# A change to a kernel

A Trainium2 kernel in raw Bass. Each change is traced through the code before it is run; then its result is given, and at the end why.

## The inputs

From the reference program:

~~~python
kernel_name = 'mk_vit_tower_d1_tok_img256_r4_34f72c'
~~~

The reference program's inputs, by name, type and shape:

~~~text
x: float32 [16, 1, 128, 512]
L0_tok_W: float32 [64, 64]
L0_tok_b: float32 [64]
L0_tok_pos_embed: float32 [1, 1024, 64]
L0_attn_Wk: float32 [64, 64]
L0_attn_bk: float32 [64]
L0_attn_Wq: float32 [64, 64]
L0_attn_bq: float32 [64]
L0_attn_Wv: float32 [64, 64]
L0_attn_bv: float32 [64]
L0_attn_Wr: float32 [64, 64]
L0_attn_br: float32 [64]
L0_ffn_gate_w: float32 [64, 16]
L0_ffn_gate_b: float32 [16]
L0_ffn_w1: float32 [16, 64, 128]
L0_ffn_w2: float32 [16, 64, 128]
L0_ffn_w3: float32 [16, 128, 64]
~~~

## The kernel

This version passes the check below. Parts that the changes do not touch are left out, as marked.

~~~python
from collections import namedtuple
from contextlib import ExitStack
import concourse.bass as bass
from concourse import mybir
F32 = mybir.dt.float32
F32R = mybir.dt.float32r
BF16 = mybir.dt.bfloat16
U32 = mybir.dt.uint32
ACT = mybir.ActivationFunctionType
ALU = mybir.AluOpType
AX_X = mybir.AxisListType.X
P = 128
IMAGES, MELS, FRAMES = 16, 128, 512
PATCH = 8
E = 64
TOKENS = (MELS // PATCH) * (FRAMES // PATCH)
HEAD = 8
HEADS2 = P // HEAD
EXPERTS, HIDDEN = 16, 128
EPS = 1e-5
PAIRS = IMAGES // 2
BLOCKS = TOKENS // P
COLS = 2 * BLOCKS
PIECE = 3
# ... lines 25 to 31 stand in the diff
GROUPS_ALL = START[PAIRS]
TILES = GROUP * max(GROUPS)
assert GROUP * min(GROUPS) * P >= 2 * 2 * TOKENS + (EXPERTS - 1) * (P - 1)
assert PIECES <= P and TILES >= (COLS * PIECES + EXPERTS * (TILE_PIECES - 1)) // TILE_PIECES
SLOTS = TILES * R
SPARE = -(-SLOTS // (PIECE * PIECES))
DRAM_PIECES = (SPARE + COLS) * PIECES
BOTH = 512
assert PIECE * PIECES <= BOTH and SLOTS * BOTH < 2 ** 23 and (SPARE + COLS) * PIECE < 256
ROUTE_RING = 3
MIXW = E + 1
ATT = ((0, 3), (3, 6), (6, 8))
BIG = 3.0e38
# ... lines 45 to 75 stand in the diff
ALONG = {4: ("att_ps_ready", 6), 8: ("k_ps_ready", 3), 12: ("logits_ps_ready", 2)}
APART = PAIRS - 2
SPAN = SUMS[-1][-1] + STORED + 1
def step_of(m, k):
    return BEGUN[m] + k - (AHEAD if m == 1 and k < 4 else 1 if m == 2 and k < 1 else 0)
# ... lines 81 to 86 left out
def nth(m):
    return sum(n < m for n in PIECED)
# ... lines 89 to 96 left out
def vit_kernel(nc, x, tok_w, tok_b, pos, wk, bk, wq, bq, wv, bv, wr, br, gate_w, gate_b, w1, w2, w3, out):
    xi_dram = nc.dram_tensor("xi_scratch", (2, 2, TOKENS, E), F32, kind="Internal").ap()
    pieces_dram = [nc.dram_tensor(f"rows_scratch{n}", (DRAM_PIECES, PIECE * 2 * E), F32, kind="Internal").ap() for n in range(3)]
    rows_dram = [d.rearrange("c (i e) -> (c i) e", i=PIECE)[0:SLOTS, :] for d in pieces_dram]
    y_dram = [nc.dram_tensor(f"y_scratch{n}", (SLOTS, E), F32, kind="Internal").ap() for n in range(3)]
    with ExitStack() as ctx:
        def sb(name, shape, dt=F32):
            return ctx.enter_context(nc.sbuf_tensor(name, shape, dt))
        def bank(name, width=512):
            return ctx.enter_context(nc.psum_tensor(name, [P, width], F32))
        def sem(name):
            return ctx.enter_context(nc.semaphore(name))
        ident = sb("ident", [P, P])
# ... lines 110 to 120 left out
        piece_id = sb("piece_id", [P, 1])
# ... lines 122 to 124 left out
        to_piece = sb("to_piece", [P, 2, 2, COLS, EXPERTS], BF16)
# ... lines 126 to 128 left out
        tiles_to_piece = sb("tiles_to_piece", [EXPERTS + 1, COLS, EXPERTS], BF16)
# ... lines 130 to 155 left out
        x_cols0 = sb("x_cols0", [P, PATCH, P])
        squares = sb("squares", [P, 2 * BLOCKS * E])
# ... lines 158 to 164 left out
        base0 = sb("base0", [P, BLOCKS, 2, E])
# ... lines 166 to 189 left out
        ssq2 = sb("ssq2", [P, COLS])
# ... lines 191 to 194 left out
        logits = sb("logits", [P, COLS, EXPERTS])
# ... lines 196 to 201 left out
        odds = sb("odds", [P, COLS])
# ... lines 203 to 206 left out
        tiles = sb("tiles", [EXPERTS, 1])
        tiles_all = sb("tiles_all", [EXPERTS + 1, P], BF16)
# ... lines 209 to 211 left out
        counted_all = sb("counted_all", [P, 2, P], BF16)
        ends = sb("ends", [EXPERTS, 1])
        past = sb("past", [EXPERTS, TILES])
        owner = [sb(f"owner{n}", [1, TILES], U32) for n in range(3)]
# ... lines 216 to 224 left out
        place_f = sb("place_f", [P, 2, COLS])
        both, slot_u = slots_u[:, 0].bitcast(U32), slots_u[:, 1].bitcast(U32)
# ... lines 227 to 233 stand in the diff
        rows_all = sb("rows_all", [P, 3, GROUP, 2, E])
        rows = [rows_all[:, n] for n in range(3)]
# ... lines 236 to 241 left out
        hid = [hid_all[:, n] for n in range(2)]
        hidT_all = sb("hidT_all", [P, 2, GROUP * P])
# ... lines 244 to 252 stand in the diff
        hx = (hx0[:, :], hid_all[:, :, :, :].rearrange("p n j h -> p (n j h)"))
        sums = sb("sums", [P, 4, TOKENS])
        w12_in = sums[:, :, :].rearrange("p a (e n h) -> p (a e) n h", n=2, h=HIDDEN)
        def rows_of(place):
            return place.rearrange("p (t b e) -> p t b e", b=2, e=E)
        y_of = [[rows_of(sums[:, r, :]), rows_of(place)] for r, place in enumerate((hx0[:, :], kexp[:, :]))]
# ... lines 259 to 263 left out
        turn_ps = bank("turn_ps")
        h_ps = bank("h_ps", 1024)
        hidT_ps = bank("hidT_ps")
        y_ps = bank("y_ps")
        wide_ps = bank("wide_ps", 1024)
        side_ps = bank("side_ps")
        wides, sides = (wide_ps, h_ps), (side_ps, hidT_ps)
        names = """const_ready tok_in_done tok_spread_done tok_turned tok_centered w_patch_done pos_loaded pos_done
# ... lines 272 to 282 left out
            piece_from_ready based route_gated gates_ps_ready gates_turned y_ps_summed
            rowsT_ps_ready rowsT_ready h_done tanh_done twice_done hid_done hidT_ps_ready hidT_ready y_done y_ready
            part_ready gated_ready result_ready""".split()
        S = {n: sem(n) for n in names}
        xi_stored = [sem(f"xi_stored{b}") for b in range(2)]
# ... lines 288 to 294 stand in the diff
        rows_zeroed = [sem(f"rows_zeroed{n}") for n in range(3)]
        block = ctx.enter_context(nc.Block())
# ... lines 297 to 304 left out
        def sums_at(s):
            for m in range(PAIRS):
                for q in range(QUARTERS):
                    if s == SUMS[m][q]:
                        yield m, q
# ... lines 310 to 316 stand in the diff
                eng.wait_ge(S[name], count)
        def wait_on(eng, signal, count):
            if count > 0:
                eng.wait_ge(signal, count)
# ... lines 321 to 324 left out
        def part_of(m, n):
            t0, t1 = ATT[n]
            wide, side = wides[second(m)], sides[second(m)]
            src = (wide[:, 0:512], wide[:, 512:1024], side[:, :])[n]
# ... lines 329 to 339 stand in the diff
        def x_half(m, b, par):
            return x[2 * m + b, 0].rearrange("(t i2) f -> t i2 f", i2=2 * PATCH)[:, par * PATCH:(par + 1) * PATCH, :]
        @block.sync
        def _(sp):
            def small(dst, src, signal="small_in"):
                sp.dma_start(dst, src).then_inc(S[signal], 16)
            def load_x(m):
                wait(sp, "x_turned", used(m))
# ... lines 348 to 437 left out
        def _(pool):
# ... lines 439 to 448 left out
            ready(gp.affine_select(out=ident[:, :], in_=ident[:, :], compare_op=ALU.not_equal, fill=1.0,
                                   base=0, pattern=[[-1, P]], channel_multiplier=1))
            hm = head_mask[:, :].rearrange("p (g j) -> p g j", j=HEAD)
            ready(gp.affine_select(out=hm, in_=hm, compare_op=ALU.is_ge, fill=0.0,
                                   base=0, pattern=[[-HEAD, HEADS2], [0, HEAD]], channel_multiplier=1))
            bm = block_mask[:, :]
            ready(gp.affine_select(out=image_mask[:, 0:1], in_=image_mask[:, 0:1], compare_op=ALU.is_ge, fill=0.0,
                                   base=E - 1, pattern=[[0, 1]], channel_multiplier=-1))
            ready(gp.affine_select(out=image_mask[:, 1:2], in_=image_mask[:, 1:2], compare_op=ALU.is_ge, fill=0.0,
                                   base=-E, pattern=[[0, 1]], channel_multiplier=1))
            pool.wait_ge(S["const_ready"], 9)
            ready(gp.affine_select(out=hm, in_=hm, compare_op=ALU.is_ge, fill=0.0,
                                   base=HEAD - 1, pattern=[[HEAD, HEADS2], [0, HEAD]], channel_multiplier=-1))
# ... lines 462 to 465 left out
            ready(gp.affine_select(out=before_f, in_=ones[:, :], compare_op=ALU.is_ge, fill=0.0,
                                   base=-1, pattern=[[1, P]], channel_multiplier=-1))
            ready(gp.affine_select(out=upto[:, :], in_=ones[0:EXPERTS, 0:EXPERTS], compare_op=ALU.is_ge, fill=0.0,
                                   base=0, pattern=[[1, EXPERTS]], channel_multiplier=-1))
            def sort_consts():
# ... lines 471 to 485 left out
                for n in range(2):
                    step(gp.affine_select(out=in_col[:, n], in_=in_col[:, n], compare_op=ALU.is_ge, fill=0.0,
                                          base=-n * P, pattern=[[EXPERTS, COLS], [1, EXPERTS]], channel_multiplier=-1))
                    step(gp.affine_select(out=at_col[:, n], in_=at_col[:, n], compare_op=ALU.not_equal, fill=1.0,
                                          base=n * P, pattern=[[-EXPERTS, COLS], [-1, EXPERTS]], channel_multiplier=1))
                step(gp.affine_select(out=tiles_f[0], in_=tiles_f[0], compare_op=ALU.is_ge, fill=0.0,
                                      base=-1, pattern=[[0, COLS], [1, EXPERTS]], channel_multiplier=-1))
                step(gp.affine_select(out=tiles_f[1], in_=tiles_f[1], compare_op=ALU.not_equal, fill=float(TILE_PIECES),
                                      base=0, pattern=[[0, COLS], [-1, EXPERTS]], channel_multiplier=1))
                pool.wait_ge(S["same_expert_ready"], 1)
                for n in range(2):
                    step(gp.affine_select(out=before_cols[:, n], in_=same_expert[:, :].unsqueeze(1).broadcast_to([P, COLS, EXPERTS]),
                                          compare_op=ALU.is_ge, fill=0.0,
                                          base=-1 - n * P, pattern=[[EXPERTS, COLS], [0, EXPERTS]], channel_multiplier=-1))
                stepped()
                last = EXPERTS - 1
# ... lines 502 to 509 left out
                step(gp.affine_select(out=tiles_f[1][:, :, last], in_=tiles_f[1][:, :, last], compare_op=ALU.is_ge, fill=-float(TILE_PIECES),
                                      base=-EXPERTS, pattern=[[0, COLS]], channel_multiplier=1))
# ... lines 512 to 514 left out
                step(gp.affine_select(out=tiles_f[1][:, :, last], in_=tiles_f[1][:, :, last], compare_op=ALU.not_equal, fill=0.0,
                                      base=-last, pattern=[[0, COLS]], channel_multiplier=1))
# ... lines 517 to 530 left out
            def scatter_place(m):
                if m >= 3:
                    wait(pool, "rowsT_ps_ready", START[m - 2])
                else:
# ... lines 535 to 545 stand in the diff
                    wait(pool, "place_ready", m + 1)
                    wait(pool, "z_split", m + 1)
# ... lines 548 to 554 left out
            def gather(m, j):
# ... lines 556 to 563 left out
                if j == 0 and apart(m):
                    wait(pool, "att_ps_ready", 3 * PAIRS)
# ... lines 566 to 568 left out
            def gather_pieces(m, j):
# ... lines 570 to 576 left out
                gp.indirect_dma_start(y_pieces[j][0:PIECES, :], None, y_dram[m % 3].rearrange("(c i) e -> c (i e)", i=PIECE),
                                      bass.IndirectOffsetOnAxis(ap=piece_from[0:PIECES, j:j + 1], axis=0)).then_inc(gathered[0][q], 16)
# ... lines 579 to 590 left out
            for s in range(SPAN):
                if 0 <= s - LAG < GROUPS_ALL:
                    wait(pool, "rowsT_ps_ready", min(s - LAG + 2, GROUPS_ALL))
                for half in (2 * s - 1, 2 * s):
                    for m, j in routes_at(half):
                        scatter_pieces(m, j)
# ... lines 597 to 603 stand in the diff
        @block.scalar
        def _(act):
            sc = nc.scalar
            def turn_x(m):
                wait_on(act, x_loaded[second(m)], 64 if m < 2 else 64 * m)
                wait(act, "mean_ps_ready", used(m))
                sc.activation(x_cols[second(m)].rearrange("p j (r f) -> p r f j", r=2),
                              x_in[second(m)].rearrange("p r (f j) -> p r f j", j=PATCH), ACT.Copy).then_inc(S["x_turned"], 1)
            def attend(m, k):
                plan, wide_ps = PLANS[m], wides[second(m)]
                if k == plan.kexp:
# ... lines 615 to 617 left out
                    sc.activation(kexp[:, :], wide_ps[:, :], ACT.Exp, bias=kshift[:, 0:1], accum_out=ksum[:, 0:1]).then_inc(S["k_exp"], 1)
                if k == plan.squares:
                    wait(act, "logits_ps_ready", used(m))
# ... lines 621 to 666 left out
            def turn(g):
# ... lines 668 to 670 left out
                sc.activation(rowsT[g % 2][:, 0:GROUP * w], turn_ps[:, 0:GROUP * w], ACT.Copy).then_inc(S["rowsT_ready"], 1)
# ... lines 672 to 681 left out
            def copy_hidT(g):
                wait(act, "hidT_ps_ready", g + 1)
                if g == 0:
                    act.wait_ge(S["h2_ready"], 3 * 2)
                wait(act, "y_done", g - 1)
                w = width(pair_of(g)[0])
                sc.activation(hidT[g % 2][:, 0:GROUP * w], hidT_ps[:, 0:GROUP * w], ACT.Copy).then_inc(S["hidT_ready"], 1)
            def copy_y(g):
                wait(act, "y_done", g + 1)
                wait_on(act, y_stored[g % 2], 16 * (g // 2))
# ... lines 692 to 709 stand in the diff
                before = summed_there(m)
                if before >= 0:
                    wait(act, "gated_ready", QUARTERS * before + q + 1)
                if n and q == 0:
                    for b in range(2):
                        act.wait_ge(xi_stored[b], 16 * PAIRS)
# ... lines 716 to 725 left out
            for s in range(SPAN):
# ... lines 727 to 730 left out
                    copy_y(g - 3)
                for m, k in steps_at(s):
# ... lines 733 to 744 stand in the diff
                    if step_of(m, 0) - 1 == s:
                        turn_x(m)
# ... lines 747 to 753 stand in the diff
            ve = nc.vector
            def setup_first():
# ... lines 756 to 761 left out
                ve.tensor_reduce(tok_mean[:, :], src, AX_X, ALU.add).then_inc(S["tok_centered"], 1)
# ... lines 763 to 786 left out
            def setup_rest():
                count = [0]
# ... lines 789 to 811 left out
                for d in range(2):
                    half = slice(d * E, (d + 1) * E)
# ... lines 814 to 857 left out
            def attend(m, k):
                plan, wide_ps, side_ps = PLANS[m], wides[second(m)], sides[second(m)]
# ... lines 860 to 925 left out
                        ve.tensor_tensor(h2[m % RING][:, blocks], src[:, :, :, 0:E], base[second(m)][:, blocks], ALU.add).then_inc(S["h2_ready"], 1)
# ... lines 927 to 946 left out
                if k == plan.count:
                    if m in PIECED:
                        count(m)
                    else:
# ... lines 951 to 956 stand in the diff
                    find_owners(m)
            def pick(m):
                wait(dve, "logits_ps_ready", m + 1)
                ve.tensor_tensor(logits[:, :, :], sides[second(m)][:, 0:COLS * EXPERTS].rearrange("p (j e) -> p j e", e=EXPERTS),
                                 gate_bias[:, :].unsqueeze(1).broadcast_to([P, COLS, EXPERTS]), ALU.add).then_inc(S["logits_ready"], 1)
                wait(dve, "logits_ready", m + 1)
                wait(dve, "weights_done", WEIGHTS)
                wait(dve, "place_summed", 2 * m)
                wait(dve, "moved_ready", nth(m))
                for r in range(2):
                    n = 10 * m + 5 * r
                    src = (logits, others)[r]
                    ve.tensor_reduce(top[r][:, :], src[:, :, :], AX_X, ALU.max).then_inc(S["picked"], 1)
# ... lines 970 to 1000 left out
            def count(m):
# ... lines 1002 to 1010 left out
                for n in range(2):
                    ve.tensor_scalar(counted_all[:, n, :], ones[:, :], counted[:, n:n + 1], None, ALU.mult).then_inc(S["counted_spread"], 1)
            def count_tiles(m):
                if m in PIECED:
                    wait(dve, "total_ps_ready", nth(m) + 1)
                else:
                    wait(dve, "rank_ps_ready", m - nth(m) + 1)
                wait(dve, "tiles_spread", m)
                each = TILE_PIECES if m in PIECED else P
                ve.tensor_scalar(filled[:, :], sides[second(m)][0:EXPERTS, 258:259], 1.0 / each, 0.5 - 0.5 / each,
                                 ALU.mult, ALU.add).then_inc(S["tiles_ready"], 1)
                wait(dve, "tiles_ready", 3 * m + 1)
                ve.tensor_scalar(rounded[:, :], filled[:, :], MAGIC, None, ALU.add).then_inc(S["tiles_ready"], 1)
                wait(dve, "tiles_ready", 3 * m + 2)
                ve.tensor_scalar(tiles[:, :], rounded[:, :], MAGIC, None, ALU.subtract).then_inc(S["tiles_ready"], 1)
                wait(dve, "tiles_ready", 3 * m + 3)
                wait(dve, "base_ps_ready", m)
                ve.tensor_scalar(tiles_all[0:EXPERTS, :], ones[0:EXPERTS, :], tiles[:, 0:1], None, ALU.mult).then_inc(S["tiles_spread"], 1)
            def find_past(m):
                ve.tensor_copy(ends[:, :], sides[second(m)][0:EXPERTS, 259:260]).then_inc(S["ends_ready"], 1)
# ... lines 1031 to 1043 stand in the diff
                    wait(dve, "ranked", 2 * m + r + 1)
                    wait(dve, "place_ready", m)
                    wait(dve, "both_ready", nth(m))
                    ve.tensor_reduce(place_f[:, r, :], placed[r][:, :, :], AX_X, ALU.add).then_inc(S["place_summed"], 1)
                wait(dve, "place_summed", 2 * m + 2)
# ... lines 1049 to 1052 left out
                if m in PIECED:
                    ve.tensor_scalar(place[m % RING][:, :, :], both[:, :, :], BOTH.bit_length() - 1, None,
                                     ALU.logical_shift_right).then_inc(S["place_ready"], 1)
                else:
# ... lines 1057 to 1079 stand in the diff
                    i = COLS * nth(m) + j
                    wait(dve, "slot_ready", nth(m) + 1)
                    wait(dve, "piece_ps_ready", i - ROUTE_RING + 1)
                    ve.tensor_scalar(route[i % ROUTE_RING][:, :, :], slot_id[:, :, :], slot[:, 0, j:j + 1], None,
                                     ALU.is_equal).then_inc(S["route_begun"], 1)
                for j in js:
                    i = COLS * nth(m) + j
                    wait(dve, "route_begun", i + 1)
                    ve.scalar_tensor_tensor(route[i % ROUTE_RING][:, :, :], slot_id[:, :, :], slot[:, 1, j:j + 1],
                                            route[i % ROUTE_RING][:, :, :].bitcast(F32), ALU.is_equal, ALU.add).then_inc(S["route_ready"], 1)
            def find_gates(j):
                n = (PAIRS - 1) % RING
                if j == 0:
                    wait(dve, "gates_ready", PAIRS)
                    h = h2[n][:, :, :, :].rearrange("p t b e -> p (t b) e")
                    wait(dve, "squared2", PAIRS)
                    ve.tensor_tensor(h, h, mean_all[n][:, :, :].rearrange("p t b -> p (t b)").unsqueeze(2).broadcast_to([P, COLS, E]),
                                     ALU.add).then_inc(S["based"], 1)
# ... lines 1098 to 1129 left out
            def sum_up(m, q):
# ... lines 1131 to 1140 left out
                ve.tensor_tensor(result[i][:, blocks], result[i][:, blocks], h2[n][:, blocks], ALU.add).then_inc(S["result_ready"], 1)
# ... lines 1142 to 1146 left out
            for s in range(SPAN):
# ... lines 1148 to 1156 left out
                for m, k in steps_at(s):
                    attend(m, k + 0.5)
# ... lines 1159 to 1165 stand in the diff
                if 0 <= s - GATES < COLS:
                    find_gates(s - GATES)
        @block.tensor
        def _(pe):
# ... lines 1170 to 1183 left out
            def embed(m, quarter):
                wide_ps = wides[second(m)]
# ... lines 1186 to 1190 left out
                for j in range(quarter * PATCH // 4, (quarter + 1) * PATCH // 4):
                    for b in range(2):
                        half = slice(b * E, (b + 1) * E)
# ... lines 1194 to 1217 left out
            def attend(m, k):
                plan, wide_ps, side_ps = PLANS[m], wides[second(m)], sides[second(m)]
# ... lines 1220 to 1258 left out
                if k == plan.logits:
                    wait(pe, "zT_ready", m + 1)
# ... lines 1261 to 1263 left out
                    mm.then_inc(S["logits_ps_ready"], 1)
                slots = side_ps[:, 0:COLS * EXPERTS]
                if k == plan.base and m in PIECED:
                    wait(pe, "counted_spread", 2 * nth(m) + 2)
                    wait(pe, "sort_consts_ready", 1)
                    wait(pe, "same_expert_ready", 2)
                    for n in range(2):
                        te.matmul(side_ps[0:EXPERTS, 258:259], same_expert_b[:, :], counted_all[:, n, 0:1], start=(n == 0), stop=(n == 1))
                    for n in range(2):
                        te.matmul(side_ps[0:PIECES, 312:328], counted_all[:, n, 0:PIECES], to_first[:, n, :], start=(n == 0), stop=(n == 1))
                    for n in range(2):
                        te.matmul(slots, before_b[:, n, :], hot_b[:, :, :].rearrange("p j e -> p (j e)"), start=(n == 0), stop=False)
# ... lines 1276 to 1290 stand in the diff
                    te.matmul(slots, tiles_all[0:EXPERTS, :], tiles_to_rows[:, :, :].rearrange("q j e -> q (j e)"), start=False, stop=True)
                    te.matmul(side_ps[0:EXPERTS, 259:260], upto[:, :], tiles[:, :], start=True, stop=True).then_inc(S["base_ps_ready"], 1)
                if k == plan.owner:
                    wait(pe, "past_ready", m + 1)
                    wait(pe, "ranked", 2 * m + 2)
                    te.matmul(side_ps[0:1, 260:260 + TILES], ones[0:EXPERTS, 0:1], past[:, :], start=True, stop=True).then_inc(S["owner_ps_ready"], 1)
# ... lines 1297 to 1319 left out
                if k == plan.rank and m not in PIECED:
                    wait(pe, "hot_sum_ready", m - nth(m) + 1)
# ... lines 1322 to 1327 left out
                if k == plan.zturn:
                    wait(pe, "z_ready", m + 1)
                    wait(pe, "mean_ready", 3 * m + 3)
                    for t in range(BLOCKS):
# ... lines 1332 to 1353 stand in the diff
                    wait(pe, "gates_turned", COLS)
                    wait(pe, "rowsT_ready", GROUPS_ALL)
                    wait(pe, "hidT_ready", GROUPS_ALL)
                    wait(pe, "hid_done", 2 * GROUPS_ALL)
                wait_on(pe, gathered[0][q], 16 * 2 * COLS // QUARTERS * (gathers(m) - 1) + 16 * COLS // QUARTERS)
# ... lines 1359 to 1371 stand in the diff
            def load_owners(g):
                m, i = pair_of(g)
                wait(pe, "owner_ready", m + 1)
                _, experts[g] = nc.values_load_multi_w_load_instructions(owner[m % 3][0:1, i * GROUP:(i + 1) * GROUP], engines=[te.engine],
                                                                         min_val=0, max_val=EXPERTS - 1,
                                                                         skip_runtime_bounds_check_because="a count of experts, held to EXPERTS - 1 by find_owners")
            def project_in(g):
                m, i = pair_of(g)
                w = width(m)
                if g == 0:
                    load_owners(0)
                    pe.wait_ge(S["experts_ready"], 4)
                    pe.wait_ge(S["zT_ready"], 2)
                wait(pe, "rowsT_ready", g + 1)
                for i, half in enumerate(HALVES):
                    wait(pe, "hid_done", 2 * g + i - 1)
                    for j in range(half.start, half.stop):
                        for w12, first in ((w_hi, True), (w_lo, False)):
                            mm = te.matmul(h_ps[0:w, j * 256:(j + 1) * 256], rowsT[g % 2][:, j * w:(j + 1) * w],
                                           w12[:, bass.ds(experts[g][j], 1), :, :].rearrange("d a n h -> d (a n h)"), start=first, stop=not first)
# ... lines 1392 to 1394 left out
            def turn_hidden(g):
# ... lines 1396 to 1401 stand in the diff
                    mm = te.transpose(hidT_ps[:, j * w:(j + 1) * w], hid[g % 2][0:w, j, :], ident[0:w, 0:w])
                mm.then_inc(S["hidT_ps_ready"], 1)
            def project_out(g):
                w = width(pair_of(g)[0])
                wait(pe, "hidT_ready", g + 1)
# ... lines 1407 to 1412 left out
            for s in range(SPAN):
                if s == XI_OUT:
                    setup_rest()
# ... lines 1416 to 1427 stand in the diff
                    project_out(g - 2)
# ... lines 1429 to 1441 stand in the diff
        "L0_ffn_w1", "L0_ffn_w2", "L0_ffn_w3"]
# ... lines 1443 to 1456 left out
~~~

## The check

Each version is built for the chip and then run in the instruction-level simulator with its race detector on. The run must end, and the outputs must be finite and agree with the reference within bounds. A version can fail by a data race, a semaphore race, a deadlock, NaN or inf, wrong values, a read of memory that it has not written, or a refusal by the build. The simulator fills memory that was never written with NaN and refuses most reads of bytes that still belong to an earlier tile. The race detector takes semaphore waits and drains, with what follows from them, as order. Queue order serves between TensorE's matmuls and transposes, except in the row-tile case below; on another engine it does not order a compute instruction's write after an earlier compute instruction's read, whatever the distance. It also counts as data races, when nothing orders them, two engines on one PSUM bank and 32-partition quadrant, reads included; two matmuls from different row tiles of one tiling mode into one bank and quadrant; and two Pool instructions in which different Q7 cores both read or both write the same 16 partitions, the cores being counted from each operand's start partition. A wait on an engine's compute instruction covers its earlier compute instructions. Most reads of SBUF or PSUM bytes last written under another tensor's name are refused, padding included.

## Change 1, to the kernel above

~~~diff
--- before.py
+++ after.py
@@ -25,7 +25,7 @@
 PIECES = (2 * P + EXPERTS * (PIECE - 1)) // PIECE
 TILE_PIECES = P // PIECE
 R = TILE_PIECES * PIECE
-PIECED = (7,)
+PIECED = (6, 7)
 GROUP = 4
 GROUPS = tuple(13 if m in PIECED else 12 for m in range(PAIRS))
 START = tuple(sum(GROUPS[:m]) for m in range(PAIRS + 1))
@@ -45,31 +45,32 @@
 ROOT = E ** -0.5
 MAGIC = float(2 ** 23)
 Plan = namedtuple("Plan", """embed squares normed bases mean means keys kmax kexp kturn queries values qexp qsum context scales mix
-    qturn mixed attend added squares2 ssq2 normed2 zturn zparts logits pick rank odds count base tiles bases2 ends owner""")
+    qturn mixed attend added squares2 ssq2 normed2 zturn zparts logits pick rank odds count base tiles bases2 moves ends owner""")
 FIRST = Plan(embed=(0.75, 1, 1.5, 2), squares=2.5, normed=2.5, bases=3.5, mean=5.5, means=5.5, keys=4.5, kmax=4.5, kexp=5, kturn=5,
              queries=(6, 6.5, 7, 7.5), values=(6.5, 6.5, 7.5, 7.5), qexp=7.5, qsum=8, context=8, scales=8.5, mix=8.5, qturn=9, mixed=9.5,
              attend=10, added=10.5, squares2=10.5, ssq2=11, normed2=11.5, zturn=12.5, zparts=12.5, logits=13, pick=13.5,
-             rank=15, odds=15, count=15, base=15.5, tiles=None, bases2=None, ends=15.5, owner=16)
+             rank=15, odds=15, count=15, base=15.5, tiles=None, bases2=None, moves=None, ends=15.5, owner=16)
 LATER = Plan(embed=(1, 1.5, 2, 2), squares=2.5, normed=2.5, bases=3.5, mean=6.5, means=6.5, keys=5, kmax=5.5, kexp=6, kturn=6,
              queries=(7, 7.5, 8, 8.5), values=(7.5, 7.5, 8.5, 8.5), qexp=8.5, qsum=9, context=9, scales=9.5, mix=10, qturn=10, mixed=10.5,
              attend=11, added=11.5, squares2=11.5, ssq2=12, normed2=12.5, zturn=13.5, zparts=13.5, logits=14, pick=14.5,
-             rank=16, odds=15.5, count=16.5, base=17, tiles=None, bases2=None, ends=17.5, owner=18)
+             rank=16, odds=15.5, count=16.5, base=17, tiles=None, bases2=None, moves=None, ends=17.5, owner=18)
 AT_ONCE = FIRST._replace(zturn=12, logits=12.5, pick=12.5, rank=13, count=13, odds=14.5, base=13.5, ends=13.5, owner=14)
 PLANS = (AT_ONCE._replace(mean=3.5), AT_ONCE._replace(mean=2.5), FIRST,
-         LATER, LATER, LATER, LATER, LATER._replace(tiles=17.5, bases2=18, ends=18.5, owner=19))
+         LATER, LATER, LATER, LATER._replace(tiles=17.5, bases2=18.75, moves=19, ends=19.5, owner=20),
+         LATER._replace(mean=8, means=8.5, tiles=17.5, bases2=18, moves=18.5, ends=18.5, owner=19))
 XI_OUT, HX_IN, X_NEXT = 2, 3, 4
 LAST_STEP = 20
 BEGUN = (0, 6, 13, 26, 39, 52, 65, 78)
 AHEAD = 4
 LAG = 23
-ROUTES = (None, None, None, None, None, None, None, 196)
-GATES = 105
+ROUTES = {6: (169, 1), 7: (196, 2)}
+GATES = 106
 SPREAD = (6, 7, 7, 6)
 EVEN, GROUPS_NEXT = 4, 13
-SCATTER = (16, 22, 28, 44, 59, 72, 85, None)
-GATHER = (38, 51, 65, 78, 91, 102, 111, 123)
-SUMS = ([[43 + 14 * m + q for q in range(4)] for m in range(5)]
-        + [[112, 113, 114, 115], [121, 122, 122, 123], [124, 125, 126, 127]])
+SCATTER = (16, 22, 28, 44, 59, 72, None, None)
+GATHER = (38, 51, 65, 78, 86, 98, 111, 124)
+SUMS = ([[43 + 14 * m + q for q in range(4)] for m in range(4)]
+        + [[94, 95, 96, 97], [107, 108, 109, 110], [122, 123, 123, 124], [125, 126, 127, 128]])
 STORED = 2
 QUARTERS = 4
 WARM = 6
@@ -227,7 +228,7 @@
         place = [sb(f"place{n}", [P, 2, COLS], U32) for n in range(RING)]
         slot, moved = slots_f[:, 0:2], slots_f[:, 2]
         moves = placed[0]
-        piece_at = sb("piece_at", [P, COLS], U32)
+        piece_at = [sb(f"piece_at{n}", [P, COLS], U32) for n in range(2)]
         piece_from = sb("piece_from", [P, COLS], U32)
         gated_route = [sb(f"gated_route{n}", [P, PIECE, PIECES]) for n in range(4)]
         route = [sb(f"route{n}", [P, PIECE, PIECES], F32R) for n in range(ROUTE_RING)]
@@ -244,9 +245,10 @@
         hidT = [hidT_all[:, n] for n in range(2)]
         one = PIECE * 2 * E
         flat = (w_patch[:, :, :, :].rearrange("p j t e -> p (j t e)"), x_in0[:, :, :].rearrange("p r f -> p (r f)"),
-                x_cols0[:, :, :].rearrange("p j c -> p (j c)"), squares[:, :])
-        pieces = [place[:, n * one:(n + 1) * one] for place, count in zip(flat, (10, 2, 2, 2)) for n in range(count)]
-        assert len(pieces) == COLS and one == PIECE * P
+                x_cols0[:, :, :].rearrange("p j c -> p (j c)"))
+        pieces = [[place[:, n * one:(n + 1) * one] for place, count in zip(flat + (last,), (10, 2, 2, 2)) for n in range(count)]
+                  for last in (base0[:, :, :, :].rearrange("p t b e -> p (t b e)"), squares[:, :])]
+        assert len(pieces[0]) == COLS and one == PIECE * P
         x_in = (x_in0[:, :, :], twice_y[:, :].rearrange("p (r f) -> p r f", r=2))
         x_cols = (x_cols0[:, :, :], rows_all[:, 0:2].rearrange("p n j a e -> p (n j a e)").rearrange("p (j c) -> p j c", c=P))
         base = (base0[:, :, :, :], hidT_all[:, :, :].rearrange("p n (t b e) -> p (n t) b e", b=2, e=E))
@@ -288,7 +290,7 @@
         x_loaded = [sem(f"x_loaded{n}") for n in range(2)]
         result_out = [sem(f"result_out{n}") for n in range(2)]
         scattered = [sem(f"scattered{n}") for n in range(3)]
-        pieces_out = sem("pieces_out")
+        pieces_out = [sem(f"pieces_out{n}") for n in range(len(PIECED))]
         rows_in = [sem(f"rows_in{n}") for n in range(3)]
         y_stored = [sem(f"y_stored{n}") for n in range(2)]
         gathered = [[sem(f"gathered{n}_{q}") for q in range(QUARTERS)] for n in range(2)]
@@ -310,7 +312,7 @@
         def routes_at(half):
             for m in PIECED:
                 for j in range(COLS):
-                    if ROUTES[m] + j // 2 == half:
+                    if ROUTES[m][0] + j // ROUTES[m][1] == half:
                         yield m, j
         def wait(eng, name, count):
             if count > 0:
@@ -329,11 +331,13 @@
             return slice(t0, t1), src[:, 0:(t1 - t0) * 2 * MIXW].rearrange("p (t b e) -> p t b e", b=2, e=MIXW)
         def wait_scattered(eng, m):
             if m in PIECED:
-                eng.wait_ge(pieces_out, 16 * COLS)
+                eng.wait_ge(pieces_out[nth(m)], 16 * COLS)
             else:
                 eng.wait_ge(scattered[m % 3], 16 * 2 * COLS * sum(n % 3 == m % 3 and n not in PIECED for n in range(m + 1)))
-        def piece_place(j):
-            return wide_ps[:, j % 2 * 512:(j % 2 + 1) * 512]
+        def in_between(m):
+            return m < PAIRS - 1
+        def piece_place(m, j):
+            return (turn_ps, hidT_ps)[j % 2][:, :] if in_between(m) else wide_ps[:, j % 2 * 512:(j % 2 + 1) * 512]
         def quarter_place(q):
             return (turn_ps[:, 0:COLS * E // QUARTERS], hidT_ps[:, 0:COLS * E // QUARTERS],
                     h_ps[:, 0:COLS * E // QUARTERS], h_ps[:, 512:512 + COLS * E // QUARTERS])[q]
@@ -535,11 +539,11 @@
                     pool.wait_ge(rows_zeroed[m % 3], 16)
             def scatter_pieces(m, j):
                 if j == 0:
-                    wait(pool, "piece_at_ready", 1)
+                    wait(pool, "piece_at_ready", nth(m) + 1)
                     scatter_place(m)
-                wait(pool, "piece_ready", j + 1)
-                gp.indirect_dma_start(pieces_dram[m % 3], bass.IndirectOffsetOnAxis(ap=piece_at[0:PIECES, j:j + 1], axis=0),
-                                      pieces[j][0:PIECES, :], None).then_inc(pieces_out, 16)
+                wait(pool, "piece_ready", COLS * nth(m) + j + 1)
+                gp.indirect_dma_start(pieces_dram[m % 3], bass.IndirectOffsetOnAxis(ap=piece_at[nth(m)][0:PIECES, j:j + 1], axis=0),
+                                      pieces[nth(m)][j][0:PIECES, :], None).then_inc(pieces_out[nth(m)], 16)
             def scatter(m, j):
                 n = m % 3
                 if j == 0:
@@ -597,7 +601,7 @@
                 for m, j in scatters_at(s):
                     scatter(m, j)
                 for m, j in gathers_at(s):
-                    if m in PIECED:
+                    if m == PAIRS - 1:
                         gather_pieces(m, j)
                     else:
                         gather(m, j)
@@ -692,18 +696,23 @@
                 w = width(pair_of(g)[0])
                 sc.activation(y[g % 2][0:w].rearrange("p j e -> p (j e)"), y_ps[0:w, 0:GROUP * E], ACT.Copy).then_inc(S["y_ready"], 1)
             def take_piece(m, j):
-                wait(act, "piece_ps_ready", j + 1)
-                if j == 0:
+                wait(act, "piece_ps_ready", COLS * nth(m) + j + 1)
+                if j == 0 and nth(m) == 0:
                     wait(act, "emb_ps_ready", 2 * PAIRS)
+                    wait(act, "x_turned", PAIRS)
+                elif j == 0:
+                    wait_scattered(act, PIECED[0])
+                    wait(act, "logits_ps_ready", PAIRS)
+                if j == COLS - 4:
                     wait(act, "mean_ps_ready", PAIRS)
-                    wait(act, "x_turned", PAIRS)
-                    wait(act, "logits_ps_ready", PAIRS)
-                sc.activation(pieces[j][0:PIECES, :], piece_place(j)[0:PIECES, 0:PIECE * 2 * E], ACT.Copy).then_inc(S["piece_ready"], 1)
+                if j == COLS - 2:
+                    wait(act, "h2_ready", 3 * PAIRS)
+                sc.activation(pieces[nth(m)][j][0:PIECES, :], piece_place(m, j)[0:PIECES, 0:PIECE * 2 * E], ACT.Copy).then_inc(S["piece_ready"], 1)
             def take_gates(j):
                 wait(act, "gates_ps_ready", j + 1)
                 if j == 0:
                     wait_scattered(act, PAIRS - 1)
-                sc.activation(pieces[j][0:PIECES, :], piece_place(j)[0:PIECES, 0:PIECE * P], ACT.Copy).then_inc(S["gates_turned"], 1)
+                sc.activation(pieces[1][j][0:PIECES, :], piece_place(PAIRS - 1, j)[0:PIECES, 0:PIECE * P], ACT.Copy).then_inc(S["gates_turned"], 1)
             def weigh(m, q):
                 n = apart(m)
                 wait_on(act, gathered[n][q], 16 * 2 * COLS // QUARTERS * gathers(m))
@@ -733,12 +742,12 @@
                     attend(m, k)
                 if 0 <= g < GROUPS_ALL:
                     activate(g)
+                for m, j in routes_at(2 * s - 1):
+                    take_piece(m, j)
                 if 0 <= g - 1 < GROUPS_ALL:
                     copy_hidT(g - 1)
                 if 0 <= s - GATES - 2 < COLS:
                     take_gates(s - GATES - 2)
-                for m, j in routes_at(2 * s - 1):
-                    take_piece(m, j)
                 for m, k in steps_at(s):
                     attend(m, k + 0.5)
                 for m in range(1, PAIRS):
@@ -747,7 +756,7 @@
                 for m, j in routes_at(2 * s):
                     take_piece(m, j)
                 for m, q in sums_at(s):
-                    if m not in PIECED:
+                    if m < PAIRS - 1:
                         weigh(m, q)
         @block.vector
         def _(dve):
@@ -951,6 +960,8 @@
                         count_tiles(m)
                 if k == plan.tiles:
                     count_tiles(m)
+                if k == plan.moves:
+                    find_moves(m)
                 if k == plan.ends:
                     find_places(m)
                 if k == plan.owner + 0.5:
@@ -1031,13 +1042,25 @@
                 wait(dve, "ends_ready", m + 1)
                 wait(dve, "owner_ps_ready", m)
                 ve.tensor_scalar(past[:, :], tile_id[:, :], ends[:, 0:1], None, ALU.is_ge).then_inc(S["past_ready"], 1)
+            def find_moves(m):
+                i = nth(m)
+                wait(dve, "base_ps_ready", m + 1)
+                wait(dve, "place_summed", 2 * m)
+                wait(dve, "moved_ready", i)
+                lbs = piece_place(m, 1)[0:PIECES, :].rearrange("p (n j e) -> p n j e", n=2, e=EXPERTS)
+                ve.tensor_scalar(moves[0:PIECES], lbs[:, 0], piece_id[0:PIECES, 0:1], None, ALU.is_le).then_inc(S["moves_ready"], 1)
+                wait(dve, "moves_ready", 2 * i + 1)
+                ve.tensor_tensor(moves[0:PIECES], moves[0:PIECES], lbs[:, 1], ALU.mult).then_inc(S["moves_ready"], 1)
+                wait(dve, "moves_ready", 2 * i + 2)
+                wait(dve, "piece_at_ready", i)
+                ve.tensor_reduce(moved[0:PIECES, :], moves[0:PIECES], AX_X, ALU.add).then_inc(S["moved_ready"], 1)
             def find_places(m):
                 wait(dve, "base_ps_ready", m + 1)
                 slots = sides[second(m)][:, 0:COLS * EXPERTS].rearrange("p (j e) -> p j e", e=EXPERTS)
                 if m not in PIECED:
                     find_past(m)
                 wait(dve, "place_summed", 2 * m)
-                wait(dve, "moved_ready", nth(m))
+                wait(dve, "moved_ready", nth(m) + (m in PIECED))
                 for r in range(2):
                     ve.tensor_tensor(placed[r][:, :, :], hot[r][:, :, :], slots, ALU.mult).then_inc(S["ranked"], 1)
                 for r in range(2):
@@ -1057,23 +1080,20 @@
                     ve.tensor_copy(place[m % RING][:, :, :], place_f[:, :, :]).then_inc(S["place_ready"], 1)
             def find_pieces(m):
                 i, side_ps = nth(m), sides[second(m)]
+                wait(dve, "slot_u_ready", i)
                 wait(dve, "place_ready", m)
                 ve.tensor_copy(both[:, :, :], place_f[:, :, :]).then_inc(S["both_ready"], 1)
                 wait(dve, "both_ready", i + 1)
+                wait(dve, "slot_ready", i)
                 ve.tensor_scalar(slot_u[:, :, :], both[:, :, :], BOTH - 1, None, ALU.bitwise_and).then_inc(S["slot_u_ready"], 1)
                 wait(dve, "slot_u_ready", i + 1)
+                wait(dve, "route_ready", COLS * i)
                 ve.tensor_copy(slot[:, :, :], slot_u[:, :, :]).then_inc(S["slot_ready"], 1)
-                lbs = piece_place(1)[0:PIECES, :].rearrange("p (n j e) -> p n j e", n=2, e=EXPERTS)
-                ve.tensor_scalar(moves[0:PIECES], lbs[:, 0], piece_id[0:PIECES, 0:1], None, ALU.is_le).then_inc(S["moves_ready"], 1)
-                wait(dve, "moves_ready", 2 * i + 1)
-                ve.tensor_tensor(moves[0:PIECES], moves[0:PIECES], lbs[:, 1], ALU.mult).then_inc(S["moves_ready"], 1)
-                wait(dve, "moves_ready", 2 * i + 2)
-                ve.tensor_reduce(moved[0:PIECES, :], moves[0:PIECES], AX_X, ALU.add).then_inc(S["moved_ready"], 1)
-                wait(dve, "moved_ready", i + 1)
-                ve.scalar_tensor_tensor(piece_at[0:PIECES, :], moved[0:PIECES, :], piece_id[0:PIECES, 0:1], side_ps[0:PIECES, 312:328],
+                ve.scalar_tensor_tensor(piece_at[i][0:PIECES, :], moved[0:PIECES, :], piece_id[0:PIECES, 0:1], side_ps[0:PIECES, 312:328],
                                         ALU.add, ALU.add).then_inc(S["piece_at_ready"], 1)
-                wait(dve, "piece_at_ready", 1)
-                ve.tensor_scalar(piece_from[0:PIECES, :], piece_at[0:PIECES, :], float(SLOTS // PIECE - 1), None, ALU.min).then_inc(S["piece_from_ready"], 1)
+                if m == PAIRS - 1:
+                    wait(dve, "piece_at_ready", i + 1)
+                    ve.tensor_scalar(piece_from[0:PIECES, :], piece_at[i][0:PIECES, :], float(SLOTS // PIECE - 1), None, ALU.min).then_inc(S["piece_from_ready"], 1)
                 find_past(m)
             def find_routes(m, js):
                 for j in js:
@@ -1159,7 +1179,7 @@
                 for m, js in routes_of(2 * s + 1):
                     find_routes(m, js)
                 for m, q in sums_at(s):
-                    if m in PIECED:
+                    if m == PAIRS - 1:
                         sum_up_pieces(m, q)
                     else:
                         sum_up(m, q)
@@ -1276,15 +1296,19 @@
                     for n in range(2):
                         mm = te.matmul(slots, counted_all[:, n, :], to_slot[:, n, :, :].rearrange("p j e -> p (j e)"), start=False, stop=False)
                     mm.then_inc(S["total_ps_ready"], 1)
-                    wait(pe, "zT_ready", m + 1)
+                if k == plan.bases2:
+                    starts = piece_place(m, 1)
+                    if in_between(m):
+                        wait(pe, "hidT_ready", step_of(m, 18) - LAG)
+                    else:
+                        wait(pe, "zT_ready", m + 1)
+                    wait(pe, "tiles_spread", m + 1)
                     for n in range(2):
-                        te.matmul(piece_place(1)[0:PIECES, :], counted_all[:, n, 0:PIECES], to_piece[:, n, :, :, :].rearrange("p a j e -> p (a j e)"),
+                        te.matmul(starts[0:PIECES, :], counted_all[:, n, 0:PIECES], to_piece[:, n, :, :, :].rearrange("p a j e -> p (a j e)"),
                                   start=(n == 0), stop=False)
-                if k == plan.bases2:
-                    wait(pe, "tiles_spread", m + 1)
+                    te.matmul(starts[0:PIECES, 256:512], tiles_all[:, 0:PIECES], tiles_to_piece[:, :, :].rearrange("q j e -> q (j e)"),
+                              start=False, stop=True)
                     te.matmul(slots, tiles_all[0:EXPERTS, :], tiles_to_slot[0:EXPERTS, :, :].rearrange("q j e -> q (j e)"), start=False, stop=True)
-                    te.matmul(piece_place(1)[0:PIECES, 256:512], tiles_all[:, 0:PIECES], tiles_to_piece[:, :, :].rearrange("q j e -> q (j e)"),
-                              start=False, stop=True)
                     te.matmul(side_ps[0:EXPERTS, 259:260], upto[:, :], tiles[:, :], start=True, stop=True).then_inc(S["base_ps_ready"], 1)
                 if k == plan.base and m not in PIECED:
                     wait(pe, "tiles_spread", m + 1)
@@ -1332,22 +1356,29 @@
                         mm = te.transpose(wide_ps[:, t * P:(t + 1) * P], z[:, t, :, :].rearrange("p b e -> p (b e)"), ident[:, :])
                     mm.then_inc(S["zT_ps_ready"], 1)
             experts = {}
-            def move_rows(m, j):
+            def move_rows(m, j, g):
+                i = COLS * nth(m) + j
                 if j == 0:
                     wait(pe, "z_split", m + 1)
-                    wait(pe, "piece_at_ready", 1)
-                wait(pe, "route_ready", j + 1)
-                wait(pe, "piece_ready", j - 1)
+                    wait(pe, "piece_at_ready", nth(m) + 1)
+                if in_between(m):
+                    wait(pe, *(("rowsT_ready", g + 2), ("hidT_ready", g))[j % 2])
+                wait(pe, "route_ready", i + 1)
+                wait(pe, "piece_ready", i - 1)
                 for n in range(PIECE):
-                    mm = te.matmul(piece_place(j)[0:PIECES, n * 2 * E:(n + 1) * 2 * E], route[j % ROUTE_RING][:, n, :],
+                    mm = te.matmul(piece_place(m, j)[0:PIECES, n * 2 * E:(n + 1) * 2 * E], route[i % ROUTE_RING][:, n, :],
                                    z_parts[m % 2][:, j // 2, j % 2, :, :].rearrange("p n e -> p (n e)"), start=True, stop=True)
                 mm.then_inc(S["piece_ps_ready"], 1)
+            def wait_pieces(half):
+                for m, j in routes_at(half):
+                    if in_between(m):
+                        wait(pe, "piece_ready", COLS * nth(m) + j + 1)
             def turn_gates(j):
                 wait(pe, "route_gated", 3 * j + 3)
-                wait(pe, "piece_ready", COLS)
+                wait(pe, "piece_ready", COLS * len(PIECED))
                 wait(pe, "gates_turned", j - 1)
                 for n in range(PIECE):
-                    mm = te.transpose(piece_place(j)[0:PIECES, n * P:(n + 1) * P], gated_route[j % 3][:, n, :], ident[:, :])
+                    mm = te.transpose(piece_place(PAIRS - 1, j)[0:PIECES, n * P:(n + 1) * P], gated_route[j % 3][:, n, :], ident[:, :])
                 mm.then_inc(S["gates_ps_ready"], 1)
             def sum_pieces(m, q):
                 if q == 0:
@@ -1359,13 +1390,14 @@
                 for i in range(COLS // QUARTERS):
                     j = q * COLS // QUARTERS + i
                     for n in range(PIECE):
-                        mm = te.matmul(quarter_place(q)[:, i * E:(i + 1) * E], pieces[j][0:PIECES, n * P:(n + 1) * P],
+                        mm = te.matmul(quarter_place(q)[:, i * E:(i + 1) * E], pieces[1][j][0:PIECES, n * P:(n + 1) * P],
                                        y_pieces[j][0:PIECES, n * E:(n + 1) * E], start=(n == 0), stop=(n == PIECE - 1))
                 mm.then_inc(S["y_ps_summed"], 1)
             def turn(g):
                 w = width(pair_of(g)[0])
                 wait_on(pe, rows_in[g % 3], 16 * (g // 3 + 1))
                 wait(pe, "rowsT_ready", g)
+                wait_pieces(2 * (g - 2 + LAG) - 1)
                 for j in range(GROUP):
                     mm = te.transpose(turn_ps[:, j * w:(j + 1) * w], rows[g % 3][0:w, j, :, :].rearrange("p n e -> p (n e)"), ident[0:w, 0:w])
                 mm.then_inc(S["rowsT_ps_ready"], 1)
@@ -1396,6 +1428,9 @@
                 w = width(pair_of(g)[0])
                 wait(pe, "hid_done", 2 * g + 2)
                 wait(pe, "hidT_ready", g)
+                wait_pieces(2 * (g + LAG))
+                if g + LAG == step_of(PIECED[0], 18):
+                    wait(pe, "moves_ready", 2)
                 if g == 0:
                     pe.wait_ge(S["owner_ready"], 2)
                 for j in range(GROUP):
@@ -1416,12 +1451,12 @@
                 g = s - LAG
                 if 0 <= g < GROUPS_ALL:
                     project_in(g)
+                for m, j in routes_at(2 * s - 1):
+                    move_rows(m, j, g)
                 if 0 <= g - 1 < GROUPS_ALL:
                     turn_hidden(g - 1)
                 for m, k in steps_at(s):
                     attend(m, k)
-                for m, j in routes_at(2 * s - 1):
-                    move_rows(m, j)
                 if 0 <= g + 2 < GROUPS_ALL:
                     turn(g + 2)
                 if 0 <= g - 2 < GROUPS_ALL:
@@ -1429,13 +1464,13 @@
                 for m, k in steps_at(s):
                     attend(m, k + 0.5)
                 for m, j in routes_at(2 * s):
-                    move_rows(m, j)
+                    move_rows(m, j, g)
                 for m, k in steps_at(s):
                     attend(m, k + 0.75)
                 if 0 <= s - GATES - 1 < COLS:
                     turn_gates(s - GATES - 1)
                 for m, q in sums_at(s):
-                    if m in PIECED:
+                    if m == PAIRS - 1:
                         sum_pieces(m, q)
 _INS = ["x", "L0_tok_W", "L0_tok_b", "L0_tok_pos_embed", "L0_attn_Wk", "L0_attn_bk", "L0_attn_Wq", "L0_attn_bq",
         "L0_attn_Wv", "L0_attn_bv", "L0_attn_Wr", "L0_attn_br", "L0_ffn_gate_w", "L0_ffn_gate_b",
~~~

### Trace

1. The hunks, in order.
   - Constants: `PIECED = (6, 7)`; `moves` joins Plan; pair 6 gets `tiles=17.5, bases2=18.75, moves=19, ends=19.5, owner=20`; pair 7 gets `mean=8, means=8.5`. ROUTES, GATES, SCATTER, GATHER and SUMS change.
   - Buffers: two `piece_at`; `pieces` becomes two lists, the first ending in `base0`, the second in `squares`; two `pieces_out` semaphores.
   - Helpers: `routes_at`, `wait_scattered`, `in_between`, `piece_place(m, j)` (`turn_ps`/`hidT_ps` for pair 6).
   - Pool: scatter counts by `nth(m)`; `gather_pieces` only for pair 7.
   - ACT: `take_piece` waits, and its place before `copy_hidT`; `pieces[1]` in `take_gates`; `weigh` for pair 6.
   - DVE: `find_moves` split off, new waits in `find_places` and `find_pieces`, `sum_up` for pair 6.
   - PE: to_piece matmuls move to `bases2`; `move_rows`, `wait_pieces`, waits in `turn` and `turn_hidden`.

2. Sizes. TOKENS = 16*64 = 1024, BLOCKS = 8, COLS = 16, PIECES = 286//3 = 95, `one` = 384. `base0` holds 8*2*64 = 1024 floats and two pieces take 768. The list has 10+2+2+2 = 16 entries. PSUM outputs need 384 columns and the count table 2*16*16 = 512; both fit one bank. `piece_at` grows by 64 bytes per partition. GROUPS_ALL = 72+26 = 98.

3. Steps of pair 6: BEGUN 65, so bases2 is 83.75, moves 84, ends 84.5, owner 85, `find_owners` 85.5. Routes at halves 169..184 are steps 85..92, even j at `2s-1`, odd j at `2s`. Pair 7's halves 196..203 are steps 98..102. Does LAST_STEP = 20 include k = 20? The generator is left out; the name suggests inclusion, and the verdict does not rest on the opposite.

4. Count table in `hidT_ps` at s = 83. PE waits `hidT_ready` for 83-23 = 60, that is `copy_hidT(59)`, which ACT issues in that step. Its matmuls follow `turn_hidden(59)`. Next writer is `turn_hidden(60)` at s = 84: `g + LAG == 83` holds, so it waits `moves_ready` 2, after DVE's second read. Can DVE reach that? `find_moves(6)` needs `base_ps_ready` 7 (s = 83), `place_summed` 12 and `moved_ready` 0. `project_in(61)` precedes the blocked `turn_hidden(60)`, so group 61's activation can proceed. No cycle is visible.

5. Flags of that group: n = 0 starts over 512 columns, n = 1 adds, and the tiles matmul adds on 256:512 where bits are set. In `side_ps`, `slots` was begun at `base` and gets its last term at bases2. The Trainium skill says a `first_mm` anywhere in the bank would clear its bits in the 32-partition quadrants that the matmul writes. Pair 7 is at k = 4 to 5.75 then; its mean matmul was at 6.5 and is now at 8, past `find_owners` at k = 7.5. The printed lines show no start in between.

6. Even pieces. s = 85, g = 62, j = 0: PE waits `rowsT_ready` 64, so ACT has emptied group 63 from `turn_ps`. `turn(64)` calls `wait_pieces(2*(62+23)-1)` = 169 and waits `piece_ready` 1. ACT takes it after `activate(62)`; before that, ACT needs nothing visibly behind `turn(64)`. Middle, s = 88, j = 6, half 175: `turn(67)` waits on 175. Last, s = 92, j = 14, half 183: `turn(71)` waits on 183.

7. Odd pieces. s = 85, j = 1: PE waits `hidT_ready` 62, given by `copy_hidT(61)` in that step. At s = 86 `turn_hidden(62)` waits on half 2*85 = 170, `piece_ready` 2. Last, s = 92, half 184: `turn_hidden(69)` at s = 93 waits on it. Order on both banks is closed between PE and ACT.

8. Does the new `take_piece` position matter? For even j, ACT takes after `activate(g)` and before `copy_hidT(g-1)`; PE issues `move_rows` before `turn_hidden(g-1)`. The orders agree.

9. Places under `pieces[0]`. `w_patch`: `emb_ps_ready` 16. `x_in0` (j = 10, 11): `x_turned` 8 waited at j = 0. `x_cols0` (j = 12, 13): `mean_ps_ready` 8 waited at j = COLS-4 = 12, step 91, against the mean at 86. `base0` (j = 14, 15): `h2_ready` 24 covers all adds reading it, from step 89.5 against step 92. Whether the mean matmul reads `w_patch` is left out; `x_cols0` is the visible place whose wait was kept.

10. Pair 7 reuses the first 14 places: j = 0 waits `pieces_out[0]` at 16*16 = 256, the full count of every scatter, and `logits_ps_ready` 8 for `squares`. An intermediate count of shared DMA increments is never waited on.

11. DVE state over two pieced pairs. `both` waits `place_ready` 7 and `slot_u_ready` 1; `slot_u` waits `slot_ready` 1; `slot` waits `route_ready` 16; `moved` waits `piece_at_ready` 1; `moves` = `placed[0]` waits `place_summed`. The read of `moved` in `find_pieces` follows `find_places`' wait for `moved_ready` nth+1. `counted_all` is read by PE up to `base_ps_ready` 7, which DVE waits before pair 7's count at 94.5. `route` uses i = 16*nth + j on writer and reader alike; pair 7 begins at 16, slot 1, on both sides.

12. Pair 6's rows. DRAM set 0 last held pair 3; `scatter_place(6)` waits `rowsT_ps_ready` START[4] = 48, so reads are over. Its gather now uses `place`, which the unchanged line fills with `both >> 9` (BOTH.bit_length()-1 = 9). SLOTS*512 < 2**23 keeps the value exact. First rows of pair 6 are turned at s = 93, after the routes; the last y copy (g = 84) falls at s = 110 and the gather at 111.

13. Tail. Last group 97: copied at s = 123, gather 124, sums 125..128. Gates: `find_gates` 106.., `turn_gates` 107.. with `piece_ready` 32; `take_gates` waits pair 7's scatters. Gather 4 at 86 overlaps the sums of pair 3 (85..88); its waits are left out, but Pool stalling there blocks nothing PE needs before step 93.

14. The open point is pair 7's mean at k = 8, now after the first queries and values (7, 7.5). Their waits and banks stand in left-out lines, so no fault is shown. The riskiest printed access is the count table in `hidT_ps`, closed by `wait(pe, "moves_ready", 2)` and `hidT_ready` 60. The forecast is a pass, with some doubt for a hang or a race in pair 7's mean.

Verdict before the run: it passes the check (chance of passing: 64 in 100).

### Result

The version passed the check. It also gave the right result on a Trainium2 chip.

## Why change 1 passed

A near version deadlocked:

~~~text
DeadlockException: Deadlock detected!
simulate(): machine quiescent with 14 timeline(s) still parked — deadlock:
  Core 0: PE waits for ACT, ACT waits for PE.
  Core 0: PE is stuck at I-14652 (Matmult, kernel.py:1402): piece_ready (Sem197) is 0 and must be >= 1. ACT I-3753 (Activation, kernel.py:710) would add 1, but comes 1 instruction after I-3752, where ACT is stuck; 31 more instructions would add to it.
  Core 0: ACT is stuck at I-3752 (EventSemaphore, just before kernel.py:710): mean_ps_ready (Sem117) is 7 and must be >= 8. PE I-14774 (Matmult, kernel.py:1326) would add 1, but comes 58 instructions after I-14652, where PE is stuck.
[cut]
~~~

From that version to this one:

~~~diff
--- before.py
+++ after.py
@@ -701,10 +701,10 @@
                     wait(act, "emb_ps_ready", 2 * PAIRS)
                     wait(act, "x_turned", PAIRS)
-                    wait(act, "mean_ps_ready", PAIRS)
-                    wait(act, "h2_ready", 3 * (PAIRS - 1))
                 elif j == 0:
                     wait_scattered(act, PIECED[0])
                     wait(act, "logits_ps_ready", PAIRS)
-                if in_between(m) and j == COLS - 2:
+                if j == COLS - 4:
+                    wait(act, "mean_ps_ready", PAIRS)
+                if j == COLS - 2:
                     wait(act, "h2_ready", 3 * PAIRS)
                 sc.activation(pieces[nth(m)][j][0:PIECES, :], piece_place(m, j)[0:PIECES, 0:PIECE * 2 * E], ACT.Copy).then_inc(S["piece_ready"], 1)
~~~

The easiest break is the ring between `take_piece` and PE. Pair 7's plan has `mean=8`, so with BEGUN 78 its mean matmul is issued at step 86. Pair 6's piece 0 is taken at step 85. There `turn(64)` calls `wait_pieces` for half 169, and PE stops until `piece_ready` is 1. ACT must therefore copy piece 0 without needing anything that PE issues later.

The line that keeps this is `if j == COLS - 4:` above `wait(act, "mean_ps_ready", PAIRS)`. It puts the wait at piece 12, step 91, five steps after the mean. Piece 12 is also the first one in `x_cols0`. In the same way `h2_ready` 24 is awaited at piece 14, step 92, after the add at 89.5 and before `base0` is overwritten.

The near version awaited `mean_ps_ready` at piece 0. Its message shows the result: PE I-14652 needs `piece_ready` 1, ACT I-3752 needs `mean_ps_ready` 8 and has 7, and PE I-14774, which would raise it, comes behind I-14652. Counted from the hunk header `+1390`, line 1402 is the transpose in `turn`, and a `piece_ready` of 1 is what half 169 asks for, so I-14652 belongs to `turn(64)`. The deciding rule comes from code and message: an in-order stream cannot pass a wait whose increment stands behind an instruction that waits for what that stream issues only after that wait.

The trace in hindsight. The forecast was right. Step 9 decided it, with "`mean_ps_ready` 8 waited at j = COLS-4 = 12, step 91, against the mean at 86". With step 6's `piece_ready` 1 at `turn(64)`, that leaves the ring open. Step 9 used it only for the overwrite. Step 6 did look for the ring, with "ACT needs nothing visibly behind `turn(64)`", but did not name the wait for `mean_ps_ready` that would close it.

Step 2 is false: "PIECES = 286//3 = 95". The value is (256 + 32)//3 = 288//3 = 96, still within 128, so nothing later changes.

Steps 3, 5, 9, 13 and 14 rested partly on left-out lines. The result settles step 14's doubt of a hang or race in pair 7's mean, and step 5's about a start flag in the bank.

To carry over. When a reused buffer's guard wait sits in a copy that the producing engine itself waits for, compare the step of the awaited increment with the step of that copy. Here the wait could not stand at piece 0, and this version puts it at the first piece that overwrites the guarded buffer.
